# A change to a kernel

A Trainium2 kernel in Tile for eight cores. Each change is traced through the code before it is run; then its result is given, and at the end why.

## The inputs

From the reference program:

~~~python
kernel_name = 'mk_adj_preln_d1_adj_256_281715'
_drawn_inputs = setup_float32
def setup_float32(seed: int = 0):
    np.random.seed(seed)
    _w = jnp.asarray
    def _rec_inputs():
        import jax
        import jax.numpy as jnp
        _gk = jax.random.key(0)
        x = -0.0005207 + 1.001 * jax.random.normal(jax.random.fold_in(_gk, 1), (8192, 256), jnp.float32)
        _a = jax.random.bernoulli(jax.random.fold_in(_gk, 2), 0.00195312, (8192, 8192))
        _a = jnp.logical_or(_a, jnp.eye(8192, dtype=bool))
        _af = _a.astype(jnp.float32)
        adj = _af
        return x, adj
    x, adj = _rec_inputs()
    def _L0_gnn_setup():
        import jax, jax.numpy as jnp
        import numpy as np
        N = 8192
        F = 256
        NEG_INF = -9000000000000000.0
        ALPHA = 0.2
        THRESH = 1e-06
        key = jax.random.key(0)
        k1, k2, k3, k4 = jax.random.split(key, 4)
        x = jax.random.normal(k1, (N, F), jnp.float32)
        h0 = jax.random.normal(k2, (N, F), jnp.float32)
        limit = float(np.sqrt(6.0 / (2 * F + 1)) * 1.414)
        a = jax.random.uniform(k3, (2 * F, 1), jnp.float32, -limit, limit)
        temp = jnp.zeros((5,), jnp.float32)
        adj = jax.random.bernoulli(k4, 0.005, (N, N)).astype(jnp.float32)
        adj = jnp.maximum(adj, jnp.eye(N, dtype=jnp.float32))
        return {'x': x, 'h0': h0, 'a': a, 'temp': temp, 'adj': adj, 'l': 1}
    _L0_gnn_all = _L0_gnn_setup()
    _L0_gnn_in = {k: v for k, v in _L0_gnn_all.items() if k in ('h0', 'a', 'temp', )}
    del _L0_gnn_all
    return {
        "x": x,
        "adj": adj,
        "L0_gnn_h0": _L0_gnn_in["h0"],
        "L0_gnn_a": _L0_gnn_in["a"],
        "L0_gnn_temp": _L0_gnn_in["temp"],
    }
def setup_float32(seed=0):
    import zlib
    import numpy as np
    out = dict(_drawn_inputs(seed))
    spreads = {'L0_gnn_temp': (0.0, 0.8)}
    factors = {}
    for name, (base, spread) in spreads.items():
        noise = np.random.default_rng([zlib.crc32(name.encode()), seed]).standard_normal(out[name].shape)
        drawn = base * np.exp(spread * noise) if base else spread * noise
        out[name] = jnp.asarray(drawn.astype(out[name].dtype))
    for name, factor in factors.items():
        out[name] = (out[name] * factor).astype(out[name].dtype)
    return out
def setup_inputs():
    return {k: jnp.asarray(v).astype(jnp.bfloat16) for k, v in setup_float32(0).items()}
~~~

## The kernel

This version passes the check below.

~~~python
import math
import concourse.tile as tile
from concourse import bass, mybir
F32 = mybir.dt.float32
BF = mybir.dt.bfloat16
I16 = mybir.dt.int16
I32 = mybir.dt.int32
A = mybir.AluOpType
AF = mybir.ActivationFunctionType
AX = mybir.AxisListType
P = 128
F = 256
T = 8
R = 8
C = 64
HW = 258
EPS = 1e-5
THRESH = 1e-6
CLAMP = 20.0
LSC = -53.0 * math.log(2.0)
ND = 4
NSTEP = 8
def input_shard_spec():
    rows = ("core_a", "core_b", "hbm")
    return {
        "x": (rows, None),
        "adj": (rows, None),
        "L0_gnn_h0": (rows, None),
    }
def kernel(tc: tile.TileContext, ins: dict, outs: list) -> None:
    nc = tc.nc
    x, adj, h0, a_in, temp = (
        ins["x"], ins["adj"], ins["L0_gnn_h0"], ins["L0_gnn_a"], ins["L0_gnn_temp"])
    out = outs[0]
    groups = [list(range(8))]
    E = mybir.EngineType
    with tc.manual_schedule(engines={E.PE, E.Activation, E.DVE}), tc.sbuf_pool(name="wp", bufs=1) as wp, tc.sbuf_pool(name="cp", bufs=1) as cp, \
            tc.sbuf_pool(name="hp", bufs=1) as hp:
        W = [wp.tile([P, 8, T * P], BF, name=f"W{s}") for s in range(NSTEP)]
        rbc = cp.tile([P, T * P], BF, name="rbc")
        ident = cp.tile([P, P], F32, name="ident")
        identb = cp.tile([P, P], BF, name="identb")
        halfb = cp.tile([P, 2], BF, name="halfb")
        pack = cp.tile([P, 16], BF, name="pack")
        avec = cp.tile([P, C], F32, name="avec")
        bvec = cp.tile([P, C], F32, name="bvec")
        msgf = cp.tile([P, T * HW // 2], F32, name="msgf")
        coe = cp.tile([P, 8], F32, name="coe")
        kk = cp.tile([P, 8], F32, name="kk")
        inv = cp.tile([P, T], F32, name="inv")
        rs = cp.tile([P, T], F32, name="rs")
        cst = cp.tile([P, 4], F32, name="cst")
        kr = cp.tile([P, T], F32, name="kr")
        msg = msgf[:].bitcast(BF)
        hv = msg.rearrange("p (t d) -> p t d", d=HW)
        hallf = hp.tile([P, R, T * HW // 2], F32, name="hallf")
        hall = hallf[:].bitcast(BF)
        def hslice(c):
            return hall[:, c // T, (c % T) * HW:(c % T) * HW + 257]
        def chunk_f32(q):
            return hallf[:, 2 * q:2 * q + 2, :].rearrange("p a b -> p (a b)").rearrange("p (r f) -> p r f", r=R)
        natd_cm = tc.sbuf_pool(name="natd", bufs=6, side="right")
        natd = natd_cm.__enter__()
        with tc.sbuf_pool(name="natp", bufs=4) as natp, \
                tc.psum_pool(name="trp", bufs=3) as trp, tc.psum_pool(name="pkp", bufs=1) as pkp:
            def pkslot():
                return pkp.tile([P, P], F32, name="pk")
            nats = {}
            signed = set()
            def load(t, s):
                pool = natd if t < ND else natp
                n = pool.tile([P, 1024], BF, name="nd" if t < ND else "np")
                nc.sync.dma_start(out=n[:], in_=adj[t * P:(t + 1) * P, s * 1024:(s + 1) * 1024])
                nats[t, s] = n
            def mask(t, s, eng):
                n = nats[t, s]
                if t < ND:
                    nc.vector.tensor_scalar(n[:], n[:], 0.0, 1.9921875, op0=A.is_gt, op1=A.mult)
                elif eng == "act":
                    nc.scalar.activation(n[:], n[:].bitcast(I16), AF.Sign, bias=cst[:, 2:3])
                    signed.add((t, s))
                else:
                    nc.vector.tensor_scalar(n[:], n[:], 0.0, None, op0=A.is_gt)
            with tc.sbuf_pool(name="s0", bufs=1) as s0:
                xs = s0.tile([P, T, F], BF, name="xs")
                xv = x.rearrange("(t p) d -> p t d", p=P)
                nc.sync.dma_start(out=xs[:, 0:4, :], in_=xv[:, 0:4, :])
                nc.sync.dma_start(out=xs[:, 4:8, :], in_=xv[:, 4:8, :])
                abc = s0.tile([P, 2 * F], BF, name="abc")
                nc.scalar.dma_start(out=abc[:], in_=a_in.rearrange("k o -> o k").partition_broadcast(P))
                tb = s0.tile([P, 5], BF, name="tb")
                nc.scalar.dma_start(out=tb[:], in_=temp.rearrange("(o k) -> o k", o=1).partition_broadcast(P))
                for t in range(ND):
                    load(t, 0)
                load(0, 1)
                load(1, 1)
                nc.gpsimd.memset(cst[:, 1:2], EPS)
                dm = s0.tile([P, 2], F32, name="dm")
                nc.scalar.activation(dm[:, 0:1], cst[:, 1:2], AF.Sqrt)
                ones = s0.tile([P, P], F32, name="ones")
                nc.gpsimd.memset(ones[:], 1.0)
                nc.gpsimd.affine_select(out=ident[:], in_=ones[:], compare_op=A.is_equal, fill=0.0,
                                        base=0, pattern=[[-1, P]], channel_multiplier=1)
                nc.gpsimd.tensor_copy(identb[:], ident[:])
                nc.gpsimd.memset(cst[:, 0:1], LSC)
                nc.gpsimd.memset(cst[:, 2:3], -0.5)
                nc.gpsimd.memset(hv[:, :, F:F + 2], 1.0)
                nc.gpsimd.memset(halfb[:], 0.5)
                pv = s0.tile([P, 8, 16], F32, name="pv")
                pk0 = s0.tile([P, 8, 16], F32, name="pk0")
                for k in range(8):
                    nc.gpsimd.memset(pv[:, k, :], float(2 ** k))
                nc.gpsimd.affine_select(out=pk0[:], in_=pv[:], compare_op=A.is_equal, fill=0.0,
                                        base=0, pattern=[[-16, 8], [-1, 16]], channel_multiplier=1)
                st = s0.tile([P, T, 6], F32, name="st")
                mv = s0.tile([P, T, 2], F32, name="mv")
                rstd = s0.tile([P, T], F32, name="rstd")
                nb = s0.tile([P, T], F32, name="nb")
                f1 = s0.tile([P, T], F32, name="f1")
                f2own = s0.tile([P, T], F32, name="f2own")
                junk = [s0.tile([P, F], F32, name=f"junk{k}") for k in range(4)]
                def stats(hf):
                    ts = slice(4 * hf, 4 * hf + 4)
                    for t in range(4 * hf, 4 * hf + 4):
                        nc.vector.bn_stats(st[:, t, :], xs[:, t, :])
                    for t in range(4 * hf, 4 * hf + 4):
                        nc.vector.bn_aggr(mv[:, t, :], st[:, t, :])
                    nc.scalar.activation(rstd[:, ts], mv[:, ts, 1], AF.Sqrt, bias=cst[:, 1:2])
                    nc.vector.reciprocal(rstd[:, ts], rstd[:, ts])
                    nc.vector.scalar_tensor_tensor(out=nb[:, ts], in0=mv[:, ts, 0], scalar=-1.0, in1=rstd[:, ts],
                                                   op0=A.mult, op1=A.mult)
                def act_h(t):
                    nc.scalar.activation(hv[:, t, 0:F], xs[:, t, :], AF.Relu, bias=nb[:, t:t + 1], scale=rstd[:, t:t + 1])
                def dve_h(t):
                    nc.vector.tensor_scalar(hv[:, t, 0:F], xs[:, t, :], rstd[:, t:t + 1], nb[:, t:t + 1], op0=A.mult, op1=A.add)
                    nc.vector.tensor_scalar(hv[:, t, 0:F], hv[:, t, 0:F], 0.0, None, op0=A.max)
                def dot(t, dst, o):
                    nc.vector.scalar_tensor_tensor(out=junk[t % 4][:], in0=hv[:, t, 0:F], scalar=1.0, in1=abc[:, o:o + F],
                                                   op0=A.mult, op1=A.mult, accum_out=dst[:, t:t + 1])
                warm = pkslot()
                for k in range(50):
                    nc.tensor.matmul(warm[:], lhsT=identb[:], rhs=identb[:], start=True, stop=True)
                stats(0)
                for t in range(4):
                    act_h(t)
                stats(1)
                for t in (4, 5):
                    act_h(t)
                nc.scalar.activation(dm[:, 1:2], cst[:, 1:2], AF.Exp)
                for t in (0, 1):
                    dot(t, f2own, F)
                for t in (6, 7):
                    dve_h(t)
                for t in (2, 3, 6, 7, 4, 5):
                    dot(t, f2own, F)
                f2tp = pkslot()
                nc.tensor.transpose(f2tp[0:8, :], f2own[:], ident[:])
                f2t = s0.tile([8, P], F32, name="f2t")
                nc.vector.tensor_copy(f2t[:], f2tp[0:8, :])
                f2all = s0.tile([C, P], F32, name="f2all")
                warm = pkslot()
                for k in range(44):
                    nc.tensor.matmul(warm[:], lhsT=identb[:], rhs=identb[:], start=True, stop=True)
                with tc.collective(replica_groups=groups, shared_outs=[hallf[:], f2all[:]], sems=2) as cc:
                    i1 = cc.remote_dma_broadcast_einops(f2all[:], f2t[:], remote_sem=cc.sems[1], repeat="R t p -> S (R t) p")
                    i0 = cc.remote_dma_broadcast_einops(hallf[:], msgf[:], remote_sem=cc.sems[0], repeat="R p f -> S p R f")
                    cc.wait_inc(cc.sems[1], i1, acquire=[f2all[:]])
                    cc.wait_inc(cc.sems[0], i0, acquire=[hallf[:]])
                for t in range(T):
                    dot(t, f1, 0)
                f1c = s0.tile([P, T], F32, name="f1c")
                nc.vector.tensor_scalar(f1c[:], f1[:], 0.8, CLAMP, op0=A.mult, op1=A.min)
                nc.vector.tensor_scalar(f1c[:], f1c[:], -CLAMP, None, op0=A.max)
                for hf in range(2):
                    psf = trp.tile([P, 512], F32, name="tr")
                    for t in range(4):
                        tt = hf * 4 + t
                        nc.tensor.matmul(psf[:, t * P:(t + 1) * P], lhsT=f1c[:, tt:tt + 1].to_broadcast([P, P]), rhs=ident[:],
                                         start=True, stop=True)
                    nc.scalar.activation(rbc[:, hf * 512:(hf + 1) * 512], psf[:], AF.Exp)
                e = s0.tile([P, 5], F32, name="e")
                nc.scalar.activation(e[:], tb[:], AF.Exp, scale=-1.0)
                with nc.allow_low_precision("exact powers of two"):
                    nc.vector.tensor_reduce(out=pack[:], in_=pk0[:].rearrange("p k n -> p n k"), axis=AX.X, op=A.add)
                for t in range(ND):
                    mask(t, 0, "dve")
                f2p = pkslot()
                nc.tensor.transpose(f2p[:, 0:C], f2all[:], ident[0:C, 0:C])
                nc.scalar.activation(avec[:], f2p[:, 0:C], AF.Exp, bias=cst[:, 0:1])
                nc.scalar.activation(bvec[:], f2p[:, 0:C], AF.Exp, bias=cst[:, 0:1], scale=0.2)
                nc.vector.tensor_scalar(e[:], e[:], 1.0, None, op0=A.add)
                nc.vector.reciprocal(coe[:, 0:5], e[:])
                om = s0.tile([P, 5], F32, name="om")
                nc.vector.tensor_scalar(om[:], coe[:, 0:5], -1.0, 1.0, op0=A.mult, op1=A.add)
                nc.vector.tensor_copy(kk[:, 0:1], om[:, 2:3])
                nc.vector.tensor_tensor(kk[:, 1:2], om[:, 1:2], coe[:, 0:1], op=A.mult)
                nc.vector.tensor_tensor(kk[:, 2:3], om[:, 1:2], om[:, 0:1], op=A.mult)
                nc.vector.tensor_scalar(kk[:, 3:4], coe[:, 3:4], -1.0, None, op0=A.mult)
            with tc.sbuf_pool(name="w2p", bufs=6) as w2p, tc.sbuf_pool(name="pkip", bufs=3) as pkip, \
                    tc.psum_pool(name="accp", bufs=ND) as accp:
                pkis = {}
                mbp_box = [None]
                def pack_piece(t, s):
                    if s == 0:
                        pkis[t] = (mbp_box[0] if t == 7 else pkip).tile([P, C, 16], I16, name="pki")
                    n = nats.pop((t, s))
                    pk = pkslot() if t < T - 1 else accp.tile([P, 512], F32, name="acc")[:, 0:P]
                    for c in range(8):
                        nc.tensor.matmul(pk[:, c * 16:(c + 1) * 16], lhsT=n[:, c * P:(c + 1) * P], rhs=pack[:],
                                         start=True, stop=True)
                    dst = pkis[t][:, s * 8:(s + 1) * 8, :]
                    src = pk[:, 0:P].rearrange("p (c k) -> p c k", k=16)
                    if (t, s) in signed:
                        nc.scalar.activation(dst, src, AF.Copy, scale=0.5, bias=127.5)
                    else:
                        nc.scalar.copy(dst, src)
                def square(t, s, eng):
                    w2 = w2p.tile([P, 8, P], BF, name="w2")
                    w = W[s][:, :, t * P:(t + 1) * P]
                    if eng == "act":
                        nc.scalar.activation(w2[:], w, AF.Square)
                    else:
                        nc.gpsimd.tensor_tensor(w2[:], w, w, op=A.mult)
                    return w2
                def l1(t, s, acc):
                    for c in range(8):
                        nc.tensor.matmul(acc[:, 0:257], lhsT=W[s][:, c, t * P:(t + 1) * P], rhs=hslice(s * 8 + c),
                                         start=(s == 0 and c == 0), stop=(s == NSTEP - 1 and c == 7))
                def norms(t, acs):
                    n = len(acs)
                    ts = slice(t, t + n)
                    for k in range(n):
                        nc.vector.reciprocal(inv[:, t + k:t + k + 1], acs[k][:, 256:257])
                    for k in range(n):
                        nc.vector.scalar_tensor_tensor(out=rs[:, t + k:t + k + 1], in0=acs[k][:, 257:258], scalar=inv[:, t + k:t + k + 1],
                                                       in1=inv[:, t + k:t + k + 1], op0=A.mult, op1=A.mult)
                    nc.vector.tensor_scalar(kr[:, ts], rs[:, ts], -1.0, kk[:, 0:1], op0=A.mult, op1=A.add)
                def scaled(t, acc):
                    tmp = mbp_box[0].tile([P, 2 * F], F32, name="tmp", bufs=2)
                    nc.scalar.activation(tmp[:, 0:F], acc[:, 0:F], AF.Copy, scale=inv[:, t:t + 1])
                    return tmp
                def epilogue(t, tmp):
                    ft, cl = tmp[:, 0:F], tmp[:, F:2 * F]
                    nc.vector.scalar_tensor_tensor(out=ft, in0=hv[:, t, 0:F], scalar=kr[:, t:t + 1], in1=ft,
                                                   op0=A.mult, op1=A.add)
                    nc.vector.tensor_scalar(cl, ft, THRESH, -THRESH, op0=A.min, op1=A.max)
                    nc.gpsimd.tensor_tensor(hv[:, t, 0:F], ft, cl, op=A.subtract)
                def sqmm(s, w2, acc):
                    for c in range(8):
                        nc.tensor.matmul(acc[:, 257:258], lhsT=w2[:, c, :], rhs=halfb[:, 0:1], start=False,
                                         stop=(s == NSTEP - 1 and c == 7), skip_group_check=True)
                accs = [accp.tile([P, 512], F32, name="acc") for _ in range(ND)]
                nextload = [(t, s) for s in range(1, NSTEP) for t in range(ND)][2:]
                prev = None
                plist = [[(t, s) for t in (4, 5, 6)] for s in range(NSTEP)] + [[]]
                for ts in plist[0]:
                    load(*ts)
                for ts in plist[0]:
                    mask(*ts, "act")
                for s in range(NSTEP):
                    for ts in plist[s + 1]:
                        load(*ts)
                    for c in range(8):
                        cc_ = s * 8 + c
                        nc.vector.tensor_scalar(W[s][:, c, :], rbc[:], avec[:, cc_:cc_ + 1], bvec[:, cc_:cc_ + 1],
                                                op0=A.mult, op1=A.max)
                    trs = []
                    def direct(t):
                        n = nats.pop((t, s))
                        tr = trp.tile([P, 1024], BF, name="tr")
                        for c in range(8):
                            nc.tensor.transpose(tr[:, c * P:(c + 1) * P], n[:, c * P:(c + 1) * P], identb[:])
                        trs.append(tr)
                        if nextload:
                            load(*nextload.pop(0))
                    def apply(t):
                        w = W[s][:].bitcast(I32)[:, :, t * 64:(t + 1) * 64]
                        nc.vector.tensor_tensor(w, trs[t][:].bitcast(I32).rearrange("p (c i) -> p c i", i=64), w, op=A.bitwise_and)
                        if s + 1 < NSTEP:
                            mask(t, s + 1, "dve")
                    pk_q = list(plist[s])
                    mk_q = list(plist[s + 1])
                    def one_pack():
                        if pk_q:
                            pack_piece(*pk_q.pop(0))
                        if mk_q:
                            mask(*mk_q.pop(0), "act")
                    direct(0)
                    direct(1)
                    direct(2)
                    if s > 0:
                        l1(0, s - 1, accs[0])
                        l1(1, s - 1, accs[1])
                    one_pack()
                    apply(0)
                    direct(3)
                    one_pack()
                    if s > 0:
                        l1(2, s - 1, accs[2])
                    one_pack()
                    if s > 0:
                        l1(3, s - 1, accs[3])
                        for t in range(ND):
                            sqmm(s - 1, prev[t], accs[t])
                    for t in range(1, ND):
                        apply(t)
                    prev = [square(t, s, "act" if t % 2 else "pool") for t in range(ND)]
                natd_cm.__exit__(None, None, None)
                mbp_cm = tc.sbuf_pool(name="mbp", bufs=1, side="right")
                mbp = mbp_cm.__enter__()
                mbp_box[0] = mbp
                def unpack_mult(t, b):
                    if b % 2 == 0:
                        mbs[0] = mbp.tile([P, 32, P], I16, name="mb")
                        for k in range(8):
                            nc.vector.tensor_scalar(mbs[0][:, :, k * 16:(k + 1) * 16], pkis[t][:, b * 16:(b + 2) * 16, :], 1 << k, None,
                                                    op0=A.bitwise_and)
                    for g in range(2):
                        w = W[2 * b + g][:, :, t * P:(t + 1) * P]
                        o = (b % 2) * 16 + g * 8
                        nc.vector.tensor_tensor(w, mbs[0][:, o:o + 8, :], w, op=A.mult)
                mbs = [None]
                steps = [(t, b) for t in range(ND, T) for b in range(4)]
                pieces = {}
                for k in range(NSTEP):
                    pieces[k + 1] = (7, k)
                w2q = {}
                accq = {}
                def produce(n):
                    t, b = steps[n]
                    unpack_mult(t, b)
                    w2q[n] = [square(t, 2 * b, "act"), square(t, 2 * b + 1, "pool" if t < T - 1 else "act")]
                def squares_mm(n):
                    t, b = steps[n]
                    for k, w2 in enumerate(w2q.pop(n)):
                        sqmm(2 * b + k, w2, accq[t])
                produce(0)
                for t in range(ND):
                    l1(t, NSTEP - 1, accs[t])
                produce(1)
                for t in range(ND):
                    sqmm(NSTEP - 1, prev[t], accs[t])
                for n, (t, b) in enumerate(steps):
                    if n in pieces:
                        load(*pieces[n])
                    if b == 0:
                        accq[t] = trp.tile([P, 512], F32, name="tr")
                    for s in (2 * b, 2 * b + 1):
                        l1(t, s, accq[t])
                    if n > 0:
                        squares_mm(n - 1)
                    if n - 1 in pieces:
                        pack_piece(*pieces[n - 1])
                    if t == ND:
                        if b == 0:
                            norms(0, accs)
                        if b in (1, 2):
                            for k in (0, 1):
                                epilogue(2 * b - 2 + k, tmps[k])
                        if b < 2:
                            tmps = [scaled(tt, accs[tt]) for tt in (2 * b, 2 * b + 1)]
                    else:
                        if b == 0:
                            norms(t - 1, [accq[t - 1]])
                            accq[t - 1, "tmp"] = scaled(t - 1, accq[t - 1])
                        if b == 1:
                            epilogue(t - 1, accq[t - 1, "tmp"])
                    if n + 2 < len(steps):
                        produce(n + 2)
                    if n in pieces:
                        mask(*pieces[n], "dve")
                    if t == T - 1 and b == 0:
                        with tc.collective(replica_groups=groups, shared_outs=[chunk_f32(0)], sems=1) as cc:
                            i0 = cc.remote_dma_broadcast_einops(chunk_f32(0), msgf[:, 0:HW], remote_sem=cc.sems[0],
                                                                repeat="R p f -> S p R f")
                            cc.wait_inc(cc.sems[0], i0, acquire=[chunk_f32(0)])
                squares_mm(len(steps) - 1)
                norms(T - 1, [accq[T - 1]])
                accq[T - 1, "tmp"] = scaled(T - 1, accq[T - 1])
                epilogue(T - 1, accq[T - 1, "tmp"])
        mbp_cm.__exit__(None, None, None)
        with tc.sbuf_pool(name="s2", bufs=1) as s2, tc.sbuf_pool(name="s2b", bufs=2) as s2b, \
                tc.sbuf_pool(name="s3", bufs=2) as s3, tc.psum_pool(name="ac2", bufs=1) as ac2:
            xo = s2.tile([P, T, F], BF, name="xo")
            nc.scalar.dma_start(out=xo[:], in_=x.rearrange("(t p) d -> p t d", p=P))
            h0s = s2.tile([P, T, F], BF, name="h0s")
            nc.scalar.dma_start(out=h0s[:], in_=h0.rearrange("(t p) d -> p t d", p=P))
            rest = hallf[:, 2:8, :]
            with tc.collective(replica_groups=groups, shared_outs=[rest], sems=3) as cc:
                incs = []
                for q in range(1, 4):
                    incs.append(cc.remote_dma_broadcast_einops(chunk_f32(q), msgf[:, q * HW:(q + 1) * HW], remote_sem=cc.sems[q - 1],
                                                               repeat="R p f -> S p R f"))
                for q in range(1, 4):
                    cc.wait_inc(cc.sems[q - 1], incs[q - 1], acquire=[chunk_f32(q)])
            outown = s2.tile([P, T, F // 2], F32, name="outown")
            gg = s2.tile([P, T], F32, name="gg")
            al = s2.tile([P, T], F32, name="al")
            nc.vector.tensor_scalar(gg[:], rs[:], coe[:, 1:2], kk[:, 1:2], op0=A.mult, op1=A.add)
            nc.vector.tensor_scalar(al[:], gg[:], kk[:, 3:4], coe[:, 1:2], op0=A.mult, op1=A.add)
            nc.vector.tensor_tensor(al[:], al[:], inv[:], op=A.mult)
            be = s2.tile([P, T, F], F32, name="be")
            def feat(c):
                r, t = c // T, c % T
                q = t // 2
                v = hall[:, 2 * q:2 * q + 2, :].rearrange("p a b -> p (a b)")
                o = (r * 2 + t % 2) * HW
                return v[:, o:o + F]
            def l2(acc, t, q, first, last):
                cs = [r * T + 2 * q + j for r in range(R) for j in range(2)]
                for n, c in enumerate(cs):
                    nc.tensor.matmul(acc[:, 0:F], lhsT=W[c // 8][:, c % 8, t * P:(t + 1) * P], rhs=feat(c),
                                     start=(first and n == 0), stop=(last and n == 15))
            def fin(acc, t):
                nc.vector.scalar_tensor_tensor(out=outown[:, t, :].bitcast(BF), in0=acc[:, 0:F], scalar=al[:, t:t + 1], in1=be[:, t, :],
                                               op0=A.mult, op1=A.add)
            def prep(t):
                nc.vector.scalar_tensor_tensor(out=be[:, t, :], in0=h0s[:, t, :], scalar=kk[:, 2:3], in1=xo[:, t, :], op0=A.mult, op1=A.add)
                nc.vector.scalar_tensor_tensor(out=be[:, t, :], in0=hv[:, t, 0:F], scalar=gg[:, t:t + 1], in1=be[:, t, :], op0=A.mult, op1=A.add)
            def send(t0, n):
                ob = s3.tile([P, R, n * F // 2], F32, name="ob")
                with tc.collective(replica_groups=groups, shared_outs=[ob[:]], sems=1) as cc:
                    i0 = cc.remote_dma_broadcast_einops(ob[:], outown[:, t0:t0 + n, :].rearrange("p t d -> p (t d)"),
                                                        remote_sem=cc.sems[0], repeat="R p f -> S p R f")
                    cc.wait_inc(cc.sems[0], i0, acquire=[ob[:]])
                ov = out.rearrange("(r t p) d -> p r t d", p=P, t=T)
                for j in range(n):
                    eng = nc.sync if (t0 + j) % 2 == 0 else nc.scalar
                    eng.dma_start(out=ov[:, :, t0 + j, :], in_=ob[:, :, j * F // 2:(j + 1) * F // 2].bitcast(BF))
            for t in range(T):
                prep(t)
            acc4 = [ac2.tile([P, 512], F32, name=f"a{t}") for t in range(4)]
            for q in range(4):
                for t in range(4):
                    l2(acc4[t], t, q, q == 0, q == 3)
            for t in range(4):
                fin(acc4[t], t)
            send(0, 2)
            send(2, 2)
            for t in range(4, T):
                acc = ac2.tile([P, 512], F32, name=f"a{t}")
                for q in range(4):
                    l2(acc, t, q, q == 0, q == 3)
                fin(acc, t)
                send(t, 1)
~~~

## The check

Each version is built for the chip and then run in the instruction-level simulator with its race detector on. The run must end, and the outputs must be finite and agree with the reference within bounds. A version can fail by a data race, a semaphore race, a deadlock, NaN or inf, wrong values, a read of memory that it has not written, or a refusal by the build. The simulator fills memory that was never written with NaN and refuses most reads of bytes that still belong to an earlier tile. Tile gives a tile its slot at its first write; tiles of one tag take their slots in the order in which the code first writes them, while other ready work may be reordered; a deadlock over slots is found when the kernel is built.

## Change 1, to the kernel above

~~~diff
--- before.py
+++ after.py
@@ -18,7 +18,7 @@
 THRESH = 1e-6
 CLAMP = 20.0
 LSC = -53.0 * math.log(2.0)
-ND = 4
+ND = 5
 NSTEP = 8
 def input_shard_spec():
     rows = ("core_a", "core_b", "hbm")
@@ -59,10 +59,10 @@
             return hall[:, c // T, (c % T) * HW:(c % T) * HW + 257]
         def chunk_f32(q):
             return hallf[:, 2 * q:2 * q + 2, :].rearrange("p a b -> p (a b)").rearrange("p (r f) -> p r f", r=R)
-        natd_cm = tc.sbuf_pool(name="natd", bufs=6, side="right")
+        natd_cm = tc.sbuf_pool(name="natd", bufs=7, side="right")
         natd = natd_cm.__enter__()
-        with tc.sbuf_pool(name="natp", bufs=4) as natp, \
-                tc.psum_pool(name="trp", bufs=3) as trp, tc.psum_pool(name="pkp", bufs=1) as pkp:
+        with tc.sbuf_pool(name="natp", bufs=3) as natp, \
+                tc.psum_pool(name="trp", bufs=2) as trp, tc.psum_pool(name="pkp", bufs=1) as pkp:
             def pkslot():
                 return pkp.tile([P, P], F32, name="pk")
             nats = {}
@@ -196,7 +196,7 @@
                 nc.vector.tensor_tensor(kk[:, 1:2], om[:, 1:2], coe[:, 0:1], op=A.mult)
                 nc.vector.tensor_tensor(kk[:, 2:3], om[:, 1:2], om[:, 0:1], op=A.mult)
                 nc.vector.tensor_scalar(kk[:, 3:4], coe[:, 3:4], -1.0, None, op0=A.mult)
-            with tc.sbuf_pool(name="w2p", bufs=6) as w2p, tc.sbuf_pool(name="pkip", bufs=3) as pkip, \
+            with tc.sbuf_pool(name="w2p", bufs=7) as w2p, tc.sbuf_pool(name="pkip", bufs=2) as pkip, \
                     tc.psum_pool(name="accp", bufs=ND) as accp:
                 pkis = {}
                 mbp_box = [None]
@@ -252,7 +252,7 @@
                 accs = [accp.tile([P, 512], F32, name="acc") for _ in range(ND)]
                 nextload = [(t, s) for s in range(1, NSTEP) for t in range(ND)][2:]
                 prev = None
-                plist = [[(t, s) for t in (4, 5, 6)] for s in range(NSTEP)] + [[]]
+                plist = [[(t, s) for t in (5, 6)] for s in range(NSTEP)] + [[]]
                 for ts in plist[0]:
                     load(*ts)
                 for ts in plist[0]:
@@ -285,25 +285,29 @@
                             pack_piece(*pk_q.pop(0))
                         if mk_q:
                             mask(*mk_q.pop(0), "act")
+                    def back(t):
+                        if s > 0:
+                            l1(t, s - 1, accs[t])
                     direct(0)
                     direct(1)
+                    back(0)
+                    one_pack()
+                    back(1)
+                    apply(0)
                     direct(2)
-                    if s > 0:
-                        l1(0, s - 1, accs[0])
-                        l1(1, s - 1, accs[1])
-                    one_pack()
-                    apply(0)
+                    back(2)
+                    apply(1)
                     direct(3)
                     one_pack()
+                    apply(2)
+                    direct(4)
+                    back(3)
+                    back(4)
                     if s > 0:
-                        l1(2, s - 1, accs[2])
-                    one_pack()
-                    if s > 0:
-                        l1(3, s - 1, accs[3])
                         for t in range(ND):
                             sqmm(s - 1, prev[t], accs[t])
-                    for t in range(1, ND):
-                        apply(t)
+                    apply(3)
+                    apply(4)
                     prev = [square(t, s, "act" if t % 2 else "pool") for t in range(ND)]
                 natd_cm.__exit__(None, None, None)
                 mbp_cm = tc.sbuf_pool(name="mbp", bufs=1, side="right")
@@ -323,7 +327,7 @@
                 steps = [(t, b) for t in range(ND, T) for b in range(4)]
                 pieces = {}
                 for k in range(NSTEP):
-                    pieces[k + 1] = (7, k)
+                    pieces[k] = (7, k)
                 w2q = {}
                 accq = {}
                 def produce(n):
@@ -340,6 +344,7 @@
                 produce(1)
                 for t in range(ND):
                     sqmm(NSTEP - 1, prev[t], accs[t])
+                tmps = []
                 for n, (t, b) in enumerate(steps):
                     if n in pieces:
                         load(*pieces[n])
@@ -351,24 +356,22 @@
                         squares_mm(n - 1)
                     if n - 1 in pieces:
                         pack_piece(*pieces[n - 1])
+                    if n in pieces:
+                        mask(*pieces[n], "dve")
+                    if n + 2 < len(steps):
+                        produce(n + 2)
                     if t == ND:
                         if b == 0:
                             norms(0, accs)
-                        if b in (1, 2):
-                            for k in (0, 1):
-                                epilogue(2 * b - 2 + k, tmps[k])
-                        if b < 2:
-                            tmps = [scaled(tt, accs[tt]) for tt in (2 * b, 2 * b + 1)]
+                        for k, tmp in tmps:
+                            epilogue(k, tmp)
+                        tmps = [(tt, scaled(tt, accs[tt])) for tt in (2 * b, 2 * b + 1) if tt < ND]
                     else:
                         if b == 0:
                             norms(t - 1, [accq[t - 1]])
                             accq[t - 1, "tmp"] = scaled(t - 1, accq[t - 1])
                         if b == 1:
                             epilogue(t - 1, accq[t - 1, "tmp"])
-                    if n + 2 < len(steps):
-                        produce(n + 2)
-                    if n in pieces:
-                        mask(*pieces[n], "dve")
                     if t == T - 1 and b == 0:
                         with tc.collective(replica_groups=groups, shared_outs=[chunk_f32(0)], sems=1) as cc:
                             i0 = cc.remote_dma_broadcast_einops(chunk_f32(0), msgf[:, 0:HW], remote_sem=cc.sems[0],
~~~

### Trace

1. The hunks, in order.
 - `ND` 4→5: tile t=4 moves from the packed path to the direct path. It touches `accp` (`bufs=ND`), the `load`/`mask` branches, the slices in `norms`, and `steps`.
 - Pools: `natd` 6→7, `natp` 4→3, `trp` 3→2 banks.
 - Pools: `w2p` 6→7, `pkip` 3→2.
 - `plist`: (4,5,6) → (5,6).
 - Main loop: new `back(t)`, and a new order of `direct`, `apply`, `one_pack` and `sqmm`.
 - `pieces[k+1]` → `pieces[k]`.
 - `tmps` starts as `[]` and now holds pairs.
 - Tail loop: `mask` and `produce(n+2)` move ahead of `norms`, `epilogue` and `scaled`.

2. PSUM. Before, `trp` 3 + `pkp` 1 + `accp` 4 = 8 banks. After, 2+1+5 = 8. The Trainium skill gives 8 banks of 2 KiB per partition. A `tr` tile is 1024 bf16 or 512 fp32, which is one bank either way. It fits exactly.

3. SBUF in bytes per partition.
 - `wp`: 8·8·1024·2 = 131072. `hallf`: 8·1032·4 = 33024. `cp`: 2048+512+256+32+32+256+256+4128+6·32 = 7712. Fixed total: 171808.
 - Main loop after: natd 14336 + natp 6144 + w2p 14336 + pkip 4096 = 38912, total 210720.
 - Tail: `mbp` = mb 8192 + tmp 2·2048 + pki 2048 = 14336, in natd's place, so again 210720.
 - The earlier tail was 171808+14336+8192+12288+6144 = 212768. The limit is about 208 KiB, and the new peak is lower.
 - With `s0` open, natd+natp is 20480 both before and after.

4. `trp` with two slots and five tiles per step: can `direct(2)` wait forever? PE, Activation and DVE run in code order.
 - In step s the two tiles of `direct(0)` and `direct(1)` fill the slots. `direct(2)` needs the bank read by `apply(0)`, which stands before it and needs only `direct(0)` and the `W[s]` writes.
 - `direct(3)` needs `apply(1)`, and `direct(4)` needs `apply(2)`; both are printed before it.
 - The next `direct(0)` and `direct(1)` need `apply(3)` and `apply(4)`, which end the step.
 - `trs` is filled in order 0..4, so `trs[t]` names the right tile. Each `apply` follows its own `direct`. No cycle.

5. `natd` and `nextload`.
 - The first loads are (0..4,0), (0,1), (1,1): seven tiles in seven slots.
 - s=0: `direct(0)` frees (0,0) and loads (2,1); then come (3,1), (4,1), (0,2), (1,2).
 - `apply(0..4)` masks (0,1)..(4,1). `apply(2)` comes after `direct(0)`, and `apply(4)` after `direct(2)`, so each key is present.
 - s=1: `apply(0)` masks (0,2), loaded at s=0. `apply(2)` masks (2,2), loaded by this step's `direct(0)`.
 - The list has 33 entries against 40 calls and is guarded by `if nextload:`. At s=7 no mask runs.
 - Every slot that is needed belongs to the piece just transposed.

6. `natp` with three slots.
 - (5,0) and (6,0) are live; `load(5,1)` takes the third slot. `load(6,1)` waits for `pack_piece(5,0)`, the first `one_pack`.
 - Could this block the sync queue? If it did, loads behind it, such as (2,1), would wait until PE reaches that pack. PE gets there through `direct(0)`, `direct(1)` and `back(0)`, none of which needs (2,1). `apply(0)`'s mask needs (0,1), loaded earlier.
 - Activation runs copy(5,0), mask(5,1), copy(6,0), mask(6,1). The last needs `load(6,1)`, freed by the earlier pack.
 - s=1 repeats this with (6,2) waiting for pack(5,1). Two `one_pack` calls drain two entries. It closes.

7. `back` and the accumulators. `back(0..4)` at s=1 runs `l1(t, 0, accs[t])`, whose first matmul has `start`. It clears the bank's bits, column 257 included. `sqmm(s-1, ...)` for all t comes after `back(4)`, so its first write to 257 overwrites and later ones add. The banks are separate per t. `W[s-1]` is finished by the previous step's `apply(3)` and `apply(4)`.

8. `w2p` with seven slots. Five `prev` tiles live across a step, and the next five squares follow the `sqmm` calls in code order. After the loop `produce(0)` takes the two spare slots. `produce(1)` waits for `prev[0]` and `prev[1]`, released by `sqmm(NSTEP - 1, prev[t], ...)`; PE before that runs only `l1(t,7)`. `produce(2)` reuses slots of prev[2] and prev[3]. In the tail at most six tiles are live after `squares_mm(n-1)`.

9. `pieces` now starts at n=0 with only 12 steps. Is `pkis[7]` complete when read?
 - (7,k) is loaded and masked at n=k and packed at n=k+1.
 - `steps[8]`=(7,0) is produced at n=6 and reads chunks 0:32, pieces 0..3. Pieces 0..5 are packed by then.
 - `steps[10]`=(7,2) is produced at n=8 and reads chunks 32:64, pieces 4..7. Piece 7 is packed at n=8 by `pack_piece(*pieces[n - 1])`, above the moved `produce(n + 2)`.
 - This is the tightest margin, and it holds. `mask` with "dve" leaves (7,k) out of `signed`, so the plain copy is right.

10. `acc` slots for piece 7. Pack at n=1 needs an `accs` bank.
 - `accs[0]` and `accs[1]` are read by `norms(0, accs)` and `scaled` at n=0. `accs[2]` and `accs[3]` are scaled at n=1, and `accs[4]` at n=2. Packs at n=1..5 take banks whose readers are issued earlier.
 - Does `produce` ahead of `norms` close a loop? At n=0 DVE runs mask(7,0), unpack(5,2), then `norms`. Activation runs square(5,4), then `scaled(0)`. None waits on PE's n=1 pack.

11. `tmps` pairs and the two `tmp` slots.
 - b=0 scales 0,1. b=1 runs epilogue 0,1 then scales 2,3. b=2 runs epilogue 2,3 then scales 4. b=3 runs epilogue 4 and leaves `[]`.
 - Each `scaled` from row 2 on waits for the GpSimd subtract of an epilogue already issued. `kr` for 0..4 is written by `norms(0, accs)` first. Rows 5, 6, 7 go through the else branch and the end.

12. `trp` in the tail: accq[5], accq[6], then accq[7] at n=8 in accq[5]'s bank. Its readers `norms(5)` and `scaled(5)` are at n=4.

13. The collective at n=8 overwrites `chunk_f32(0)`, ranks 0 and 1, meaning s=0,1. `l1(7,0)` and `l1(7,1)` are issued before it at n=8, and later `l1` calls read s≥2. Its source, rows t=0,1, was finished by epilogues at n=1.

14. Values for t=4. The direct path masks with 1.9921875 and ANDs bits. The packed path multiplied row-wise by 2^k, which `inv` and `rs` cancel. Row 4 now follows the form of rows 0..3, and `inv`, `rs` and layer 2 use the same `W`.

15. Weighing. No place was left open. The riskiest access is `produce(10)` reading pieces 4..7 of `pkis[7]`, closed by `pack_piece(*pieces[n - 1])` standing before `produce(n + 2)` at n=8. Next is the two-slot `tr` ring, closed by `apply(0)` before `direct(2)`. The forecast is that the version passes.

Verdict before the run: it passes the check (chance of passing: 87 in 100).

### Result

The version passed the check.

## Why change 1 passed

A near version read memory that it had not written, or went out of bounds:

~~~text
concourse.bass_interp.WorkerFailure: Worker process crashed during simulation: 1 (exit code 1), 2 (exit code 1), 3 (exit code 1), 4 (exit code 1), 5 (exit code 1), 6 (exit code 1), 7 (exit code 1), 8 (exit code 1)
Worker 1 raised RuntimeError: Attempt to read data for sbuf tensor pki_2055 (id: 165) accessed memory that's potentially conflicting with
- nd_1393 (line 72, id: 128)
(The other workers' errors are in this exception's `raised`, and on stderr.)
~~~

From that version to this one:

~~~diff
--- before.py
+++ after.py
@@ -328,5 +328,5 @@
                 pieces = {}
                 for k in range(NSTEP):
-                    pieces[k + 1] = (7, k)
+                    pieces[k] = (7, k)
                 w2q = {}
                 accq = {}
~~~

The tightest place is the handover of piece 7's mask tile. `pkis[7]` is filled one `pack_piece(7, k)` per tail step, while `unpack_mult` reads it in 32-chunk blocks: `pkis[t][:, b * 16:(b + 2) * 16, :]`. With `ND = 5` there are 12 steps, and (7,2) is `steps[10]`. It is produced at n=8 and needs pieces 4 to 7.

With `pieces[k] = (7, k)`, piece 7 is loaded and masked at n=7 and packed at n=8 by `pack_piece(*pieces[n - 1])`, which stands above `produce(n + 2)`. All 64 chunks are therefore written before the read.

The near version keeps `pieces[k + 1]`, so piece 7 is packed only at n=9. At n=8 the last eight chunks of `pki` are unwritten. That tile lies in `mbp`, which took over the place of `natd` after `natd_cm.__exit__`. The message says exactly this: reading `pki_2055` met bytes that still belong to `nd_1393`. The rule comes from the message and the stated check: most reads of bytes still owned by an earlier tile are refused, this one among them.

In the kernel before the change there were 16 steps. (7,2) was `steps[14]`, produced at n=12, after the last pack at n=9, so `k + 1` was safe there.

The trace in hindsight. Step 9 decided it, with the right indices: pieces 4..7 read at n=8, piece 7 packed at n=8 above `produce(n + 2)`.

Step 8 holds as well: five tiles of `prev` in seven slots leave two for `produce(0)`, and `produce(2)` is issued at n=0, after the `sqmm` calls that read all five `prev` tiles, so the slots of prev[2] and prev[3] are free for it.

The pass settles the doubts over the two-slot `tr` ring, the three `natp` slots and the full eight PSUM banks; the chip was not run.

To carry over. When tiles move between paths and a software-pipelined loop gets shorter, recompute for each block the trip that writes its last piece and the trip that first reads it, including the order within that trip.
